# A change to a kernel

A Trainium2 kernel in raw Bass. Each change is traced through the code before it is run; then its result is given, and at the end why.

## The inputs

The reference program's inputs, by name, type and shape:

~~~text
x: float32 [8, 256, 256]
ctx_1024: float32 [8, 77, 256]
fside_BxS2_0: float32 [8, 77]
mask_BxS2_bk0: bool [8, 77]
g_xattn: float32 [4]
g_ffn: float32 [4]
L0_xattn_Wq: float32 [256, 256]
L0_xattn_bq: float32 [256]
L0_xattn_Wk: float32 [256, 256]
L0_xattn_bk: float32 [256]
L0_xattn_Wv: float32 [256, 256]
L0_xattn_bv: float32 [256]
L0_ffn_gate_w: float32 [8, 256]
L0_ffn_gate_bias: float32 [8]
L0_ffn_w1: float32 [8, 256, 256]
L0_ffn_w3: float32 [8, 256, 256]
L0_ffn_w2: float32 [8, 256, 256]
L0_ffn_sw1: float32 [512, 256]
L0_ffn_sw3: float32 [512, 256]
L0_ffn_sw2: float32 [256, 512]
L1_xattn_Wq: float32 [256, 256]
L1_xattn_Wk: float32 [256, 256]
L1_xattn_Wv: float32 [256, 256]
L1_xattn_Wo: float32 [256, 256]
L1_ffn_centroids: float32 [8, 256]
L1_ffn_ln_g: float32 [8, 256]
L1_ffn_ln_b: float32 [8, 256]
L1_ffn_w1: float32 [8, 256, 1024]
L1_ffn_b1: float32 [8, 1024]
L1_ffn_w2: float32 [8, 1024, 256]
L1_ffn_b2: float32 [8, 256]
L2_xattn_ln_x_g: float32 [256]
L2_xattn_ln_x_b: float32 [256]
L2_xattn_ln_l_g: float32 [256]
L2_xattn_ln_l_b: float32 [256]
L2_xattn_q_gamma: float32 [64]
L2_xattn_k_gamma: float32 [64]
L2_xattn_W_q: float32 [256, 256]
L2_xattn_W_kv: float32 [256, 512]
L2_xattn_W_out: float32 [256, 256]
L2_xattn_b_out: float32 [256]
L2_ffn_Ws1: float32 [256, 128]
L2_ffn_Ws2: float32 [128, 256]
L2_ffn_W1: float32 [8, 256, 128]
L2_ffn_W2: float32 [8, 128, 256]
L2_ffn_Wr: float32 [256, 8]
L3_xattn_Wq: float32 [256, 256]
L3_xattn_bq: float32 [256]
L3_xattn_Wkv: float32 [256, 512]
L3_xattn_bkv: float32 [512]
L3_xattn_Wp: float32 [256, 256]
L3_xattn_bp: float32 [256]
L3_ffn_Wg: float32 [256, 8]
L3_ffn_bg: float32 [8]
L3_ffn_We: float32 [8, 256, 256]
L3_ffn_be: float32 [8, 256]
~~~

## The kernel

This version passes the check below. Parts that the changes do not touch are left out, as marked.

~~~python
from contextlib import ExitStack
import concourse.bass as bass
import numpy as np
from concourse import mybir
F32 = mybir.dt.float32
BF16 = mybir.dt.bfloat16
I32 = mybir.dt.int32
U8 = mybir.dt.uint8
ALU = mybir.AluOpType
ACT = mybir.ActivationFunctionType
AX_X = mybir.AxisListType.X
P = 128
BATCH, SEQ, DIM = 8, 256, 256
TOKENS = BATCH * SEQ
TILES = TOKENS // P
# ... lines 16 to 19 left out
EXPERTS = 8
LN_EPS = 1e-5
ROOM = 4608
def wait(eng, sem, value):
    if isinstance(value, int) and value <= 0:
        return
    eng.wait_ge(sem, value)
def wait_apart(eng, sem, value, passed):
    wait(eng, sem, value)
    eng.sem_inc(passed, 1)
def steps(eng, n, body):
    body(0)
    with eng.Fori(1, n - 1) as i:
        body(i)
    body(n - 1)
def is_step(i, n):
    return isinstance(i, int) and i == n
# ... lines 37 to 49 left out
class Chip:
    def __init__(self, nc, ctx):
        self.nc, self.ctx = nc, ctx
        sb = self.sb
# ... lines 54 to 59 left out
        self.bank = ctx.enter_context(nc.psum_tensor("bank", [P, 8, 512], F32))
        self.ctxT = sb("ctxT", [P, KD, CTX], F32)
        self.room = sb("room", [P, ROOM], F32)
# ... lines 63 to 70 left out
    def sb(self, name, shape, dt):
        return self.ctx.enter_context(self.nc.sbuf_tensor(name, shape, dt))
# ... lines 73 to 92 left out
class Stage:
    def __init__(self, chip, name, ctx):
        self.chip, self.nc, self.name, self.ctx = chip, chip.nc, name, ctx
    def sb(self, name, shape, dt=F32):
        return self.ctx.enter_context(self.nc.sbuf_tensor(f"{self.name}_{name}", shape, dt))
    def sem(self, name):
        semaphore = self.nc.alloc_semaphore(name=f"{self.name}_{name}")
        self.chip.finished.append(semaphore)
        return semaphore
class LentStage(Stage):
# ... lines 103 to 105 left out
    def sb(self, name, shape, dt=F32):
        words = int(np.prod(shape[1:])) // (2 if dt == BF16 else 1)
        for n, area in enumerate(self.areas):
            at = self.used[n]
            if at + words <= area.shape[1]:
                self.used[n] += words
                room = area[0:shape[0], at:at + words]
                if dt != F32:
                    room = room.bitcast(dt)
                axes = ["a", "b", "c"][:len(shape) - 1]
                return room.rearrange(f"p ({' '.join(axes)}) -> p {' '.join(axes)}", **dict(zip(axes, shape[1:])))
        return super().sb(name, shape, dt)
# ... lines 118 to 133 left out
        self.constants, self.moments, self.again = st.chip.powers, moments, again
# ... lines 135 to 157 left out
class NextNorm:
# ... lines 159 to 174 left out
        before = t - self.depth + 1
# ... lines 176 to 200 left out
    def scalar(self, act, t, u):
        if self.keep is not None:
            act.wait_ge(self.main.normed, t + 1)
            act.activation(nth(self.keep, t), self.xn[:, u, :], ACT.Copy).then_inc(self.kept, 1)
        act.wait_ge(self.transposed, t + 1)
        bank = self.banks[u % len(self.banks)]
        if self.affine is None:
            act.activation(self.chip.xnT[:, :, span(t, P)],
                           bank[:, 0:DIM].rearrange("p (k n) -> p k n", k=KD),
                           ACT.Copy).then_inc(self.copied, 1)
# ... lines 211 to 218 left out
        self.groups = TILES // self.per
    def group(self, g):
        return [(t, t % self.norm.depth) for t in range(self.per * g, self.per * g + self.per)]
    def vector(self, dve, before=lambda g: None):
# ... lines 223 to 238 left out
class Loads:
# ... lines 240 to 242 left out
    def place(self, dram, *shape, parts=P):
        n = int(np.prod(shape))
        room = self.chip.room[0:parts, self.at:self.at + n]
        self.at += n
        assert self.at <= ROOM
        if len(shape) == 2:
            room = room.rearrange("p (k n) -> p k n", k=shape[0])
# ... lines 250 to 256 left out
    def sync(self, sp):
        for room, dram in self.copies:
            sp.dma_start(room, dram).then_inc(self.loaded, 16)
# ... lines 260 to 270 left out
class Clearing:
    def __init__(self, st, scratch, strips, part=0, parts=1):
        slots = scratch.rows.rearrange("(p r) d -> p (r d)", p=P)
        size = slots.shape[1] // parts
        self.slots = slots[:, part * size:(part + 1) * size]
# ... lines 276 to 280 left out
    def sync(self, sp, n):
        sp.wait_ge(self.zeros_ready, 1)
        sp.dma_start(self.slots[:, span(n, self.width)], self.zeros[:, :]).then_inc(self.cleared, 16)
    def finish(self, sp):
        sp.wait_ge(self.cleared, 16 * self.strips)
# ... lines 286 to 342 left out
class ContextOfOneHead(Loads):
# ... lines 344 to 355 left out
        self.groups = [(m, h) for m in range(KD) for h in range(2)]
        self.k_bank, self.v_bank = [chip.bank[:, n, :] for n in range(4)], [chip.bank[:, n, :] for n in (4, 5)]
    def ready(self, eng):
        eng.wait_ge(self.loaded, 16 * len(self.copies))
# ... lines 360 to 389 left out
        bank = chip.bank
# ... lines 391 to 562 left out
def multi_head_attention(chip, given, layer, gate, norm_args, feed, clear=None, areas=()):
    nc = chip.nc
    key_bias = given.key_bias
    with ExitStack() as ctx:
        st = LentStage(chip, f"l{layer}x", ctx, areas)
        bank = chip.bank
# ... lines 569 to 634 left out
        def _(pe):
# ... lines 636 to 715 left out
            def batch(b, ahead):
                for u in range(TPB):
                    t = TPB * b + u
                    first = is_step(t, 0)
                    pe.wait_ge(probs_ready, t + 1)
                    for half in range(2):
                        groups = (2 * half, 2 * half + 1)
# ... lines 723 to 747 left out
        def _(act):
# ... lines 749 to 760 left out
            def copy_scores(t, u, groups=range(GROUPS)):
                wait(act, shifted, t - 1)
                for g in groups:
                    act.wait_ge(scores_ready, GROUPS * t + g + 1)
                    act.activation(raw[:, u, g * width:(g + 1) * width], s_bank[g % 2][:, 0:width],
                                   ACT.Copy).then_inc(scores_copied, 1)
# ... lines 767 to 770 left out
            def high_probsT(t, g):
                act.wait_ge(probs_transposed, GROUPS * t + g + 1)
                wait(act, attended, t)
                act.activation(probsT[0][:, g * GROUP * P:(g + 1) * GROUP * P], p_bank[g % 2][0:KEYS, 0:GROUP * P],
                               ACT.Copy).then_inc(high_copied, 1)
            def copy_mixedT(t):
                act.wait_ge(mixed_transposed, t + 1)
                wait(act, out_ready, t)
                act.activation(mixedT[:, :, :], n_bank[:, 0:DIM].rearrange("p (k n) -> p k n", k=KD),
                               ACT.Copy).then_inc(mixedT_ready, 1)
# ... lines 781 to 787 left out
            act.activation(v_parts[0][:, :, :], v1[:, :, :, :].rearrange("p b h d -> p b (h d)"),
                           ACT.Copy).then_inc(v_high_ready, 1)
            def batch(b, ahead):
                for u in range(TPB):
                    t = TPB * b + u
                    for half in range(2):
                        groups = (2 * half, 2 * half + 1)
# ... lines 795 to 812 left out
        def _(dve):
# ... lines 814 to 878 left out
            def batch(b, ahead):
                for u in range(TPB):
                    t = TPB * b + u
                    for half in range(2):
                        groups = (2 * half, 2 * half + 1)
# ... lines 884 to 964 left out
def latent_attention(chip, given):
    nc = chip.nc
    gate, both = 2, 2 * DIM
    with ExitStack() as ctx:
        st = Stage(chip, "l2x", ctx)
        bank = chip.bank
# ... lines 971 to 1005 left out
        sem = st.sem
# ... lines 1007 to 1028 left out
        def _(pe):
# ... lines 1030 to 1153 left out
            def batch(b, ahead):
                behind = not is_step(b, 0)
# ... lines 1156 to 1190 left out
        def _(act):
# ... lines 1192 to 1201 left out
            def copy_context():
                copy_context_turned(0)
                for b in range(BATCH):
# ... lines 1205 to 1207 left out
                    act.activation(c_k[:, b, :], kv_bank[b % 2][0:KEYS, 0:DIM], ACT.Copy).then_inc(c_k_copied, 1)
                    act.activation(c_v[:, b, :], kv_bank[b % 2][0:KEYS, DIM:both], ACT.Copy).then_inc(c_v_copied, 1)
# ... lines 1210 to 1212 left out
            def copy_context_keys():
                for b in range(BATCH):
                    act.wait_ge(c_k_transposed, b + 1)
                    act.activation(c_kT[:, :, b * KEYS:(b + 1) * KEYS], turn_bank[b % 2][:, 0:KD * KEYS].rearrange(
                        "p (k n) -> p k n", k=KD), ACT.Copy).then_inc(c_kT_ready, 1)
            def latents(b):
                wait(act, projected, TPB * b)
                act.activation(latT[:, :, :], chip.xnT[:, :, span(b, SEQ)], ACT.Copy).then_inc(latT_ready, 1)
            def copy_projections(b, u):
# ... lines 1222 to 1225 left out
                act.activation(qk[:, u, 0:DIM], q_bank[:, 0:DIM], ACT.Copy).then_inc(qk_copied, 1)
                act.activation(qk[:, u, DIM:both], y_bank[:, 0:DIM], ACT.Copy).then_inc(qk_copied, 1)
                out = (v[:, slot, u * DIM:(u + 1) * DIM] if isinstance(slot, int) else
                       v[:, bass.ds(slot, 1), u * DIM:(u + 1) * DIM].rearrange("p a d -> p (a d)"))
                act.activation(out, y_bank[:, DIM:both], ACT.Copy).then_inc(v_copied, 1)
# ... lines 1231 to 1233 left out
            def place_qkT(b):
                for u in range(TPB):
                    wait(act, scores_ready, SH * b)
                    act.wait_ge(qk_transposed, TPB * b + u + 1)
                    act.activation(qT[:, :, u * P:(u + 1) * P], qk_bank[u][:, 0:KD * P].rearrange("p (k n) -> p k n", k=KD),
                                   ACT.Copy, scale=gamma[:, 0:1]).then_inc(qkT_ready, 1)
                    act.activation(kT[:, :, KEYS + u * P:KEYS + (u + 1) * P],
                                   qk_bank[u][:, KD * P:2 * KD * P].rearrange("p (k n) -> p k n", k=KD),
                                   ACT.Copy).then_inc(qkT_ready, 1)
# ... lines 1243 to 1249 left out
            def copy_probsT(b, s):
# ... lines 1251 to 1253 left out
                act.activation(probsT[:, s, P:3 * P], p_bank[0][:, P:3 * P], ACT.Copy).then_inc(even_copied, 1)
            def copy_mixedT(b):
                act.wait_ge(mixed_transposed, b + 1)
                wait(act, out_ready, TPB * b)
                act.activation(mixedT[:, :, :, :].rearrange("p u k n -> p (u k n)"), n_bank[:, 0:TPB * DIM],
                               ACT.Copy).then_inc(mixedT_ready, 1)
# ... lines 1260 to 1295 left out
        def _(dve):
            def constants():
# ... lines 1298 to 1464 left out
class Chain:
    def __init__(self, eng, sem):
        self.eng, self.sem, self.count = eng, sem, 0
    def __call__(self, instruction):
        self.count += 1
        instruction.then_inc(self.sem, 1)
        self.eng.wait_ge(self.sem, self.count)
class Feed:
# ... lines 1473 to 1485 left out
    def high(self, act, i, u):
        c = 2 * i + u
        act.wait_ge(self.loaded[u], 16 * i + 16)
        act.activation(self.high_part[:, span(c, self.chunk)], self.staging[:, u, :],
                       ACT.Copy).then_inc(self.high_ready, 1)
    def low(self, eng, i, u):
        c = 2 * i + u
        eng.wait_ge(self.high_ready, c + 1)
# ... lines 1494 to 1511 left out
def relu_square_experts(chip, a, ahead):
    nc = chip.nc
    gate = 4 + 2
    with ExitStack() as ctx:
        st = Stage(chip, "l2f", ctx)
        bank = chip.bank
        norm = NextNorm(st, [bank[:, n, :] for n in (6, 7)], depth=8)
        sb, sem = st.sb, st.sem
# ... lines 1520 to 1522 left out
        first, prob = sb("first", [P, TILES, EXPERTS]), sb("prob", [P, TILES, EXPERTS])
# ... lines 1524 to 1534 left out
        with nc.Block() as block:
# ... lines 1536 to 1541 left out
            def _(pe):
# ... lines 1543 to 1552 left out
                def results(n):
# ... lines 1554 to 1611 left out
        with nc.Block() as block:
# ... lines 1613 to 1651 left out
            def _(dve):
                def body():
                    def expert(e):
                        for n in range(blocks):
# ... lines 1656 to 1658 left out
                            for j in range(per):
                                t = n * per + j
                                dve.wait_ge(y_ready, TILES * e + t + 1)
                                share = prob[:, t, e:e + 1] if isinstance(e, int) else prob[:, t, bass.ds(e, 1)]
# ... lines 1663 to 1665 left out
                    steps(dve, EXPERTS, expert)
# ... lines 1667 to 1684 left out
def nth_row(dram, i):
    if isinstance(i, int):
        return dram[i]
    return dram[bass.ds(i, 1), :, :].rearrange("a p m -> p (a m)")
def linear_experts(chip, a, high, low, out):
    nc = chip.nc
    gate = 4 + 3
    with ExitStack() as ctx:
        st = Stage(chip, "l3f", ctx)
        bank = chip.bank
        sb, sem = st.sb, st.sem
# ... lines 1696 to 1699 left out
        first, second = (sb(n, [P, TILES, EXPERTS]) for n in ("first", "second"))
# ... lines 1701 to 1709 left out
        passed, stored = sem("passed"), sem("stored")
# ... lines 1711 to 1713 left out
        def _(sp):
# ... lines 1715 to 1717 left out
            rows = out.rearrange("(t p) d -> p t d", p=P)
            for t in range(0, TILES, 2):
                sp.wait_ge(x_done, t + 2)
                sp.dma_start(rows[:, t:t + 2, :], chip.x[:, t:t + 2, :]).then_inc(stored, 16)
            sp.wait_ge(stored, 16 * TILES // 2)
        @block.tensor
        def _(pe):
# ... lines 1725 to 1728 left out
            def step(i):
                for u in range(2):
                    t = 2 * i + u
                    for j in range(halves):
                        wait(pe, added, EXPERTS * t - EXPERTS + 2 * j + 2)
                        n = 0
                        for left, right in ((x_high, high), (x_low, high), (x_high, low)):
                            for k in range(KD):
                                n += 1
                                at = k * EXPERTS * DIM + 2 * j * DIM
                                last = pe.matmul(bank[:, j, :], left[:, k, span(t, P)], right[:, at:at + 2 * DIM],
                                                 start=(n == 1), stop=(n == 3 * KD))
                        last.then_inc(experts_ready, 1)
                        if j == 2:
                            pe.wait_ge(share_ready, t + 1)
                            wait(pe, shareT_ready, t)
                            pe.transpose(bank[0:EXPERTS, 4, 0:P], share[:, u, :], chip.ident[:, :]).then_inc(share_transposed, 1)
                    pe.wait_ge(shareT_ready, t + 1)
                    wait(pe, x_done, t)
                    pe.matmul(bank[:, 5, 0:DIM], shareT[:, :], be[:, :], start=True, stop=True).then_inc(bias_ready, 1)
            steps(pe, TILES // 2, step)
        @block.scalar
        def _(act):
            for k in range(KD):
                act.activation(x_high[:, k, :], chip.xnT[:, k, :], ACT.Copy).then_inc(x_high_ready, 1)
            act.wait_ge(exp_wanted, 1)
            act.activation(gates[:, :, :], gates[:, :, :], ACT.Exp).then_inc(exp_ready, 1)
            def copy_share(t, u):
                wait(act, added, EXPERTS * (t - 1))
                wait(act, share_transposed, t - 1)
                act.activation(share[:, u, :], nth(gates, t), ACT.Copy).then_inc(share_ready, 1)
            act.wait_ge(gates_ready, 1)
            copy_share(0, 0)
            def step(i):
                for u in range(2):
                    t = 2 * i + u
                    if not (u == 1 and is_step(i, TILES // 2 - 1)):
                        copy_share(t + 1, 1 - u)
                    act.wait_ge(share_transposed, t + 1)
                    wait(act, bias_ready, t)
                    act.activation(shareT[:, :], bank[0:EXPERTS, 4, 0:P], ACT.Copy).then_inc(shareT_ready, 1)
            steps(act, TILES // 2, step)
        @block.vector
        def _(dve):
# ... lines 1773 to 1787 left out
            pick_largest(dve, chain, gates, order, first, work, column)
            chain(dve.scalar_tensor_tensor(out=rest[:, :, :], in0=first[:, :, :], scalar=-HIDE, in1=gates[:, :, :],
                                           op0=ALU.mult, op1=ALU.add))
            pick_largest(dve, chain, rest, order, second, work, column)
            chain(dve.tensor_tensor(first[:, :, :], first[:, :, :], second[:, :, :], ALU.add))
            chain(dve.tensor_tensor(gates[:, :, :], gates[:, :, :], first[:, :, :], ALU.mult))
# ... lines 1794 to 1798 left out
            def step(i):
                for u in range(2):
                    t = 2 * i + u
                    dve.wait_ge(share_ready, t + 1)
                    for e in range(EXPERTS):
                        j = e // 2
                        if e % 2 == 0:
                            dve.wait_ge(experts_ready, halves * t + j + 1)
                        source = bank[:, j, (e % 2) * DIM:(e % 2 + 1) * DIM]
                        if e == 0:
                            wait(dve, x_done, t - 1)
                            dve.tensor_scalar(total[:, u, :], source, share[:, u, 0:1], None,
                                              ALU.mult).then_inc(added, 1)
                        else:
                            dve.wait_ge(added, EXPERTS * t + e)
                            dve.scalar_tensor_tensor(out=total[:, u, :], in0=source, scalar=share[:, u, e:e + 1],
                                                     in1=total[:, u, :], op0=ALU.mult, op1=ALU.add).then_inc(added, 1)
                    dve.wait_ge(added, EXPERTS * t + EXPERTS)
                    dve.tensor_tensor(nth(chip.x, t), nth(chip.x, t), total[:, u, :], ALU.add).then_inc(passed, 1)
                    dve.wait_ge(passed, t + 1)
                    dve.wait_ge(bias_ready, t + 1)
                    dve.tensor_tensor(nth(chip.x, t), bank[:, 5, 0:DIM], nth(chip.x, t), ALU.add).then_inc(x_done, 1)
            steps(dve, TILES // 2, step)
class Scratch:
    def __init__(self, nc, name, slots):
        self.tiles = slots // P
# ... lines 1825 to 1831 stand in the diff
        sb, sem = st.sb, st.sem
        self.chosen = sb("chosen", [P, TILES, EXPERTS], BF16)
        self.chosen_sum = sb("chosen_sum", [P, EXPERTS])
        self.sum_parts = sb("chosen_sum_bf16", [P, EXPERTS], BF16)
        self.tri = sb("tri", [P, P])
        self.earlier, self.ones = sb("earlier", [P, P], BF16), sb("ones", [P, P], BF16)
        self.starts = sb("starts", [P, TILES])
        self.before = sb("before", [P, EXPERTS, EXPERTS])
# ... lines 1840 to 1845 left out
        self.own = sb("own", [P, TILES, EXPERTS]) if picks > 1 else self.place
        self.position = sb("position", [P, TILES])
        self.slot = [sb(f"slot{k}", [P, TILES], I32) for k in range(picks)]
# ... lines 1849 to 1870 left out
    def vector(self, dve, chain, masks, rank_bank, count_bank):
# ... lines 1872 to 1874 left out
        if self.picks == 1:
# ... lines 1876 to 1894 left out
        for k in range(self.picks):
# ... lines 1896 to 1906 left out
def scatter_rows(pool, slot, t, source, scratch, scattered):
    pool.indirect_dma_start(out=scratch.rows, out_offset=bass.IndirectOffsetOnAxis(ap=slot[:, t:t + 1], axis=0),
                            in_=source[:, t, :], in_offset=None).then_inc(scattered, 16)
def gather_rows(pool, slot, t, target, scratch, gathered):
    pool.indirect_dma_start(out=target[:, t, :], out_offset=None, in_=scratch.results,
# ... lines 1912 to 1915 left out
class SharedExperts:
# ... lines 1917 to 1920 left out
        self.bank = st.chip.bank
# ... lines 1922 to 1945 left out
    def down(self, pe, n):
        pe.wait_ge(self.low_ready, self.CHUNKS * n + self.CHUNKS)
        for j in range(self.TILES_EACH):
            wait(pe, self.x_added, self.TILES_EACH * n + j - 1)
            i = 0
            for h, w in ((self.hidden_high, 0), (self.hidden_low, 0), (self.hidden_high, 1)):
                for c in range(self.CHUNKS):
                    i += 1
                    at = 8 * DIM + c * DIM
                    last = pe.matmul(self.bank[:, 4 + j, 0:DIM], h[:, n % 2, c, j * P:(j + 1) * P],
                                     self.weights[w][:, at:at + DIM], start=(i == 1), stop=(i == PARTS * self.CHUNKS))
            last.then_inc(self.out_ready, 1)
    def high_x(self, act, n):
        wait(act, self.h_ready, self.CHUNKS * (n - 1))
        act.activation(self.x_high[:, n % 2, :, :], self.chip.xnT[:, :, span(n, self.WIDTH)],
                       ACT.Copy).then_inc(self.x_high_ready, 1)
# ... lines 1962 to 1965 left out
    def scalar(self, act, n):
        for c in range(self.CHUNKS):
# ... lines 1968 to 1975 left out
            act.activation(self.hidden_high[:, n % 2, c, :], self.hidden[:, c % 2, :], ACT.Copy).then_inc(self.high_ready, 1)
# ... lines 1977 to 2023 left out
def silu_experts(chip, a, weights, ahead):
    nc = chip.nc
    gate = 4 + 0
    with ExitStack() as ctx:
        st = Stage(chip, "l0f", ctx)
        bank = chip.bank
        sb, sem = st.sb, st.sem
        scratch = chip.scratch[0]
# ... lines 2032 to 2047 left out
        with nc.Block() as block:
            @block.sync
            def _(sp):
# ... lines 2051 to 2055 left out
                clearing.finish(sp)
# ... lines 2057 to 2086 left out
        with nc.Block() as block:
            @block.gpsimd
            def _(pool):
                for k in range(2):
                    for t in range(TILES):
                        scatter_rows(pool, sort.slot[k], t, chip.keep, scratch, scattered)
# ... lines 2093 to 2107 left out
        with ExitStack() as inner:
            st3 = LentStage(chip, "l0r", inner, [chip.room])
            n = sort.tiles
            lanes = SlotLanes(st3, scratch, bank[:, 7, :], n, sort.expert_of, behind=2)
            placed = PlacedWeights(st3, split, 4 * DIM, lanes.AHEAD)
# ... lines 2113 to 2120 left out
            def _(sp):
                lanes.sync(sp, placed, h_ready)
            @block.tensor
            def _(pe):
                def up(i, q):
                    j, u = lanes.AHEAD * i + q, q % 2
                    placed.ready(pe, i, q)
                    pe.wait_ge(lanes.low_ready, j + 1)
                    wait(pe, hidden_ready, j - 1)
                    for m in range(4):
                        s = 0
                        for x, w in ((lanes.high, 0), (lanes.low, 0), (lanes.high, 1)):
                            for k in range(KD):
                                s += 1
                                at = k * 2 * DIM + m * P
                                last = pe.matmul(bank[:, u, m * P:(m + 1) * P], placed.parts[w][:, q, at:at + P],
                                                 x[:, u, k, :], start=(s == 1), stop=(s == PARTS * KD))
                    last.then_inc(h_ready, 1)
                def down(i, q, e):
                    j, u = lanes.AHEAD * i + q, q % 2
                    pe.wait_ge(low_ready, j + 1)
                    wait(pe, lanes.y_copied, j - 1)
                    s = 0
                    for h, w in ((hidden_high, 0), (hidden_low, 0), (hidden_high, 1)):
                        for c in range(KD):
                            s += 1
                            last = pe.matmul(bank[:, 2 + u, 0:DIM], h[:, q, c * P:(c + 1) * P],
                                             expert_part(split[:, w, :, :], e, 4 * DIM + c * DIM, DIM), start=(s == 1), stop=(s == PARTS * KD))
                    last.then_inc(lanes.y_ready, 1)
                lanes.tensor_loop(pe, up, down)
            @block.scalar
            def _(act):
                def step(i, q):
                    j, u = lanes.AHEAD * i + q, q % 2
                    act.wait_ge(h_ready, j + 1)
                    wait(act, hidden_ready, j - lanes.AHEAD + 1)
                    act.activation(squash[:, q, :], bank[:, u, 0:DIM], ACT.Tanh, scale=0.5).then_inc(squashed, 1)
                lanes.scalar_loop(act, step, bank, h_ready)
            @block.vector
            def _(dve):
                def step(i, q):
                    j, u = lanes.AHEAD * i + q, q % 2
                    dve.wait_ge(squashed, j + 1)
                    dve.scalar_tensor_tensor(out=squash[:, q, :], in0=squash[:, q, :], scalar=1.0,
                                             in1=bank[:, u, 0:DIM], op0=ALU.add, op1=ALU.mult).then_inc(gated, 1)
                    dve.wait_ge(gated, j + 1)
                    wait(dve, low_ready, j - lanes.AHEAD + 1)
                    dve.tensor_tensor(hidden[:, q, :], squash[:, q, :], bank[:, u, DIM:2 * DIM],
                                      ALU.mult).then_inc(hidden_ready, 1)
                lanes.vector_loop(dve, step, bank)
            @block.gpsimd
            def _(pool):
                def step(i, q):
                    j = lanes.AHEAD * i + q
                    wait(pool, lanes.y_ready, j - lanes.AHEAD + 1)
                    wait_apart(pool, hidden_ready, j + 1, hidden_passed)
                    pool.tensor_copy(hidden_high[:, q, :], hidden[:, q, :]).then_inc(high_ready, 1)
                    pool.wait_ge(high_ready, j + 1)
                    pool.tensor_tensor(hidden_low[:, q, :], hidden[:, q, :], hidden_high[:, q, :],
                                       ALU.subtract).then_inc(low_ready, 1)
                lanes.gpsimd_loop(pool, step)
        combine(chip, "l0c", ahead, sort, scratch, weight, {}, shared, parts[1])
class PlacedWeights:
    def __init__(self, st, split, width, slots, room=None):
        self.split, self.width, self.slots = split, width, slots
        self.room = room or st.sb("placed", [P, slots, 2, width], BF16)
        self.parts = [self.room[:, :, n, :] for n in range(2)]
        self.copied = [st.sem(f"placed{q}") for q in range(slots)]
    def copy(self, sp, lanes, i, q, e, released):
        slot = q % self.slots
        wait(sp, released, lanes.AHEAD * i + q - self.slots + 1)
        sp.dma_start(self.room[:, slot, :, :],
                     self.split[:, :, bass.ds(e, 1), 0:self.width].rearrange("p w a n -> p w (a n)")).then_inc(
            self.copied[slot], 16)
    def ready(self, pe, i, q):
        rounds = SlotLanes.AHEAD // self.slots
        pe.wait_ge(self.copied[q % self.slots], 16 * (rounds * i + q // self.slots) + 16)
class TileConstants:
    def __init__(self, st, columns, rows):
        self.columns, self.rows = columns, rows
        self.columns_now = st.sb("columns_now", [P, SlotLanes.AHEAD, columns.shape[2]])
        self.row_now = st.sb("row_now", [P, SlotLanes.AHEAD, DIM])
        self.loaded = [st.sem(f"constants_loaded{q}") for q in range(SlotLanes.AHEAD)]
    def load(self, sp, lanes, i, q, e):
        wait(sp, lanes.y_copied, lanes.AHEAD * i + q - lanes.AHEAD + 1)
        sp.dma_start(self.columns_now[:, q, :], self.columns[:, bass.ds(e, 1), :].rearrange("p a n -> p (a n)")).then_inc(
            self.loaded[q], 16)
        sp.dma_start(self.row_now[:, q, :],
                     self.rows[bass.ds(e, 1), :].rearrange("a n -> (a n)").partition_broadcast(P)).then_inc(
            self.loaded[q], 16)
    def ready(self, eng, i, q):
        eng.wait_ge(self.loaded[q], 32 * i + 32)
class SlotLanes:
# ... lines 2214 to 2224 stand in the diff
        if constants is not None:
# ... lines 2226 to 2232 stand in the diff
        at = self.expert_of[0:1, j:j + 1] if isinstance(j, int) else self.expert_of[0:1, bass.ds(j, 1)]
        return eng.value_load(at, min_val=0, max_val=EXPERTS - 1)
    def experts(self, engine, j, n):
        at = self.expert_of[0:1, j:j + n] if isinstance(j, int) else self.expert_of[0:1, bass.ds(j, n)]
        _, values = self.chip.nc.values_load_multi_w_load_instructions(
            at, engines=[engine], min_val=0, max_val=EXPERTS - 1,
            skip_runtime_bounds_check_because="the sort counts up to EXPERTS - 1 at most")
        return values
    def sync(self, sp, placed, released):
        def load(i, q):
            j = self.AHEAD * i + q
            wait(sp, self.turned, j - self.AHEAD + 1)
            sp.dma_start(self.rows[:, q, :], self.rows_of(self.scratch.rows, j)).then_inc(self.rows_loaded[q], 16)
        def bring(i, q, e=None):
            if e is None:
                e = self.expert(sp, self.AHEAD * i + q)
            if self.constants is not None:
                self.constants.load(sp, self, i, q, e)
            placed.copy(sp, self, i, q, e, released)
        for q in range(self.AHEAD):
            load(0, q)
# ... lines 2254 to 2280 stand in the diff
            pe.wait_ge(self.rows_loaded[q], 16 * i + 16)
            wait(pe, self.scaled_ready if self.constants else self.low_ready, j)
            for k in range(KD):
# ... lines 2284 to 2329 stand in the diff
        def split(i, q):
            j, u = self.AHEAD * i + q, q % 2
            act.wait_ge(self.turned, j + 1)
            rows = self.turned_rows()
            if self.constants is not None:
                self.constants.ready(act, i, q)
                wait(act, self.low_ready, j - 1)
                columns = self.constants.columns_now
                for k in range(KD):
                    last = act.activation(self.scaled[:, u, k, :], self.turn_bank[:, k * P:(k + 1) * P], ACT.Identity,
                                          scale=columns[:, q, k:k + 1], bias=columns[:, q, KD + k:KD + k + 1])
                last.then_inc(self.scaled_ready, 1)
                act.wait_ge(self.scaled_ready, j + 1)
                rows = self.scaled[:, u, :, :]
            wait(act, multiplied, j - 1)
            act.activation(self.high[:, u, :, :], rows, ACT.Copy).then_inc(self.high_ready, 1)
        def copy_y(i, q):
# ... lines 2347 to 2353 stand in the diff
            dve.wait_ge(self.high_ready, self.AHEAD * i + q + 1)
            rows = self.turned_rows() if self.constants is None else self.scaled[:, q % 2, :, :]
            dve.tensor_tensor(self.low[:, q % 2, :, :], rows, self.high[:, q % 2, :, :],
                              ALU.subtract).then_inc(self.low_ready, 1)
        def add_bias(i, q):
# ... lines 2359 to 2365 stand in the diff
    with ExitStack() as inner:
        st = LentStage(chip, name, inner, areas)
        groups = 4
        per = TILES // groups
        norm = NextNorm(st, [chip.bank[:, n, :] for n in (6, 7)], depth=2 * per, **norm_args)
        targets = [chip.keep] + [st.sb(f"gathered{k}", [P, TILES, DIM]) for k in range(1, sort.picks)]
        gathered = [st.sem(f"gathered{g}") for g in range(groups)]
# ... lines 2373 to 2376 left out
        def in_turn(shared_part, eng, group, after):
            beside = groups // 2 if shared_part else 0
            if shared_part:
                shared_part(eng, part, lambda n: group(n - part[after]) if n in part[after:after + beside] else None)
            for g in range(beside, groups + 1):
# ... lines 2382 to 2384 left out
        def _(sp):
            sp.wait_ge(gathered[groups - 1], 16 * per * sort.picks)
            ahead.sync(sp)
        @block.gpsimd
        def _(pool):
            for g in range(groups + early):
                for t in range(per * g, min(per * g + per, TILES)):
                    for k in range(sort.picks):
                        gather_rows(pool, sort.slot[k], t, targets[k], scratch, gathered[g])
# ... lines 2394 to 2396 left out
        def _(dve):
            def add_up(g):
                dve.wait_ge(gathered[g], 16 * per * sort.picks)
                for k in range(sort.picks):
                    for t, u in buffers(g):
                        if k > 0:
                            dve.wait_ge(part_added, (sort.picks - 1) * t + k)
                        dve.scalar_tensor_tensor(out=chip.x[:, t, :], in0=targets[k][:, t, :], scalar=weight[k][:, t:t + 1],
                                                 in1=chip.x[:, t, :], op0=ALU.mult, op1=ALU.add).then_inc(
                            norm.x_updated if k == sort.picks - 1 else part_added, 1)
                norm.vector_stats(dve, *buffers(g))
            def group(g):
                if g < groups:
# ... lines 2410 to 2428 left out
def relu_experts(chip, a, weights, split_before, ahead):
    nc = chip.nc
    gate = 4 + 1
    with ExitStack() as ctx:
        st = Stage(chip, "l1f", ctx)
        bank = chip.bank
        sb, sem = st.sb, st.sem
        scratch = chip.scratch[1]
# ... lines 2437 to 2451 left out
        chunk, slots = 1024, 4
        group = slots
        first = split_before // chunk
        groups = (EXPERTS * per_expert // chunk - first) // group
        by_gpsimd = groups // 2
        staging = chip.room[:, 0:slots * chunk].rearrange("p (s n) -> p s n", s=slots)
        w_loaded, w_split = [sem(f"w_loaded{q}") for q in range(slots)], [sem(f"w_split{q}") for q in range(slots)]
        high_ready = sem("w_high_ready")
        def load_weights(sp, g):
            for n in range(group):
                c, turn = group * g + n, g
                wait(sp, w_split[n % slots], turn)
                sp.dma_start(staging[:, n % slots, :], a["L1_ffn_weights"][:, span(first + c, chunk)]).then_inc(
                    w_loaded[n % slots], 16)
        def high_parts(act, g):
            for n in range(group):
                c, turn = group * g + n, g
                act.wait_ge(w_loaded[n % slots], 16 * turn + 16)
                act.activation(high[:, span(first + c, chunk)], staging[:, n % slots, :], ACT.Copy).then_inc(high_ready, 1)
        def low_parts(eng, g):
            for n in range(group):
                c = group * g + n
                eng.wait_ge(high_ready, c + 1)
                eng.tensor_tensor(low[:, span(first + c, chunk)], staging[:, n % slots, :], high[:, span(first + c, chunk)],
                                  ALU.subtract).then_inc(w_split[n % slots], 1)
        with nc.Block() as block:
            @block.sync
            def _(sp):
# ... lines 2480 to 2483 left out
                for rows, w in ((latent_g, "ln_l_g"), (latent_b, "ln_l_b")):
                    sp.dma_start(rows[:, :], a[f"L2_xattn_{w}"]).then_inc(columns_loaded, 16)
                for g in range(1, groups):
# ... lines 2487 to 2494 left out
            def _(act):
                act.wait_ge(tanh_wanted, 1)
                act.activation(weight[:, :], weight[:, :], ACT.Tanh, scale=0.5).then_inc(tanh_ready, 1)
                for g in range(groups):
                    high_parts(act, g)
            @block.vector
            def _(dve):
# ... lines 2502 to 2513 left out
                for g in range(by_gpsimd, groups):
                    low_parts(dve, g)
            @block.gpsimd
            def _(pool):
# ... lines 2518 to 2520 left out
                for t in range(TILES):
                    scatter_rows(pool, sort.slot[0], t, chip.keep, scratch, scattered)
                pool.wait_ge(scattered, 16 * TILES)
        with ExitStack() as inner:
            st2 = LentStage(chip, "l1r", inner, [chip.room])
# ... lines 2526 to 2533 left out
            placed = PlacedWeights(st2, split, KD * hidden_width, 2, places)
# ... lines 2535 to 2546 left out
            def _(pe):
# ... lines 2548 to 2561 left out
                def down(i, q, e):
                    j, u = lanes.AHEAD * i + q, q % 2
                    pe.wait_ge(low_ready, j + 1)
                    wait(pe, lanes.y_copied, j - 1)
                    s = 0
                    for h, w in ((hidden_high, 0), (hidden_low, 0), (hidden_high, 1)):
                        for c in range(chunks):
                            s += 1
                            last = pe.matmul(bank[:, 2 + u, 0:DIM], h[:, u, c * P:(c + 1) * P],
                                             expert_part(split[:, w, :, :], e, KD * hidden_width + c * DIM, DIM),
                                             start=(s == 1), stop=(s == PARTS * chunks))
                    last.then_inc(lanes.y_ready, 1)
                lanes.tensor_loop(pe, up, down)
            @block.scalar
            def _(act):
                def step(i, q):
                    j, u = lanes.AHEAD * i + q, q % 2
                    act.wait_ge(biased, j + 1)
                    wait(act, lanes.y_ready, j - 1)
                    act.activation(hidden_high[:, u, :], hidden[u], ACT.Relu).then_inc(high_ready, 1)
                lanes.scalar_loop(act, step, bank, h_ready)
            @block.vector
            def _(dve):
                def step(i, q):
                    j, u = lanes.AHEAD * i + q, q % 2
                    lanes.constants.ready(dve, i, q)
                    dve.wait_ge(h_ready, j + 1)
                    wait(dve, low_ready, j - 1)
                    dve.tensor_tensor(hidden[u].rearrange("p (c n) -> p c n", c=chunks),
                                      h_bank[u].rearrange("p (c n) -> p c n", c=chunks),
                                      lanes.constants.columns_now[:, q, 2 * KD:].unsqueeze(2).to_broadcast([P, chunks, P]),
                                      ALU.add).then_inc(biased, 1)
                    dve.wait_ge(high_ready, j + 1)
                    dve.scalar_tensor_tensor(out=hidden_low[:, u, :], in0=hidden[u], scalar=0.0, in1=hidden_high[:, u, :],
                                             op0=ALU.max, op1=ALU.subtract).then_inc(low_ready, 1)
# ... lines 2597 to 2646 left out
def program(nc, a, out):
    with ExitStack() as ctx:
        chip = Chip(nc, ctx)
        chip.out = out
        chip.scratch = [Scratch(nc, "l0", slot_tiles(2) * P), Scratch(nc, "l1", slot_tiles(1) * P)]
        first = ctx.enter_context(ExitStack())
# ... lines 2653 to 2660 left out
def lay_out(inputs):
# ... lines 2662 to 2706 left out
    experts = np.concatenate([by_rows(up, KD).reshape(P, EXPERTS, -1),
# ... lines 2708 to 2719 left out
def kernel(**inputs):
# ... lines 2721 to 2725 left out
    places = {n[len("in_"):]: nc.dram_tensor(n, v.shape, mybir.dt.from_np(v.dtype), kind="ExternalInput").ap()
# ... lines 2727 to 2731 left out
~~~

## The check

Each version is built for the chip and then run in the instruction-level simulator with its race detector on. The run must end, and the outputs must be finite and agree with the reference within bounds. A version can fail by a data race, a semaphore race, a deadlock, NaN or inf, wrong values, a read of memory that it has not written, or a refusal by the build. The simulator fills memory that was never written with NaN and refuses most reads of bytes that still belong to an earlier tile.

## Change 1, to the kernel above

~~~diff
--- before.py
+++ after.py
@@ -1825,7 +1825,7 @@
         self.rows = nc.dram_tensor(f"{name}_rows", [slots, DIM], F32, kind="Internal").ap()
         self.results = nc.dram_tensor(f"{name}_results", [slots, DIM], F32, kind="Internal").ap()
 def slot_tiles(picks):
-    return picks * TILES + EXPERTS
+    return picks * TILES + EXPERTS - 1
 class Sorting:
     def __init__(self, st, picks):
         self.picks, self.tiles = picks, slot_tiles(picks)
@@ -2214,11 +2214,12 @@
     AHEAD = 4
     def __init__(self, st, scratch, turn_bank, n, expert_of, room=None, constants=None, behind=1):
         self.chip, self.scratch, self.turn_bank, self.n, self.behind = st.chip, scratch, turn_bank, n, behind
+        self.groups = -(-n // self.AHEAD)
         self.expert_of, self.constants = expert_of, constants
         sb, sem = st.sb, st.sem
         if room is None:
-            room = sb("room", [P, self.AHEAD + 2, DIM])
-        self.rows, self.y = room[:, 0:self.AHEAD, :], room[:, self.AHEAD:self.AHEAD + 2, :]
+            room = sb("room", [P, 2 * self.AHEAD, DIM])
+        self.rows, self.y = room[:, 0:self.AHEAD, :], room[:, self.AHEAD:2 * self.AHEAD, :]
         self.high, self.low = (sb(nm, [P, 2, KD, P], BF16) for nm in ("xT_high", "xT_low"))
         self.rows_loaded = [sem(f"rows_loaded{u}") for u in range(self.AHEAD)]
         self.turned, self.high_ready, self.low_ready = sem("turned"), sem("xT_high_ready"), sem("xT_low_ready")
@@ -2226,7 +2227,12 @@
             self.scaled = sb("xT_scaled", [P, 2, KD, P])
             self.scaled_ready = sem("xT_scaled_ready")
         self.y_ready, self.y_copied = sem("y_ready"), sem("y_copied")
-        self.stored = [sem(f"stored{u}") for u in range(2)]
+        self.stored = [sem(f"stored{q}") for q in range(self.AHEAD)]
+    def lanes_of(self, i):
+        return range(min(self.AHEAD, self.n - self.AHEAD * i) if isinstance(i, int) else self.AHEAD)
+    def left_over(self, finish):
+        for j in range(self.n - self.behind, self.n):
+            finish(j // self.AHEAD, j % self.AHEAD)
     def rows_of(self, dram, j):
         return dram[span(j, P), :]
     def expert(self, eng, j):
@@ -2254,27 +2260,33 @@
             if q < placed.slots:
                 bring(0, q)
         def step(i):
-            last = is_step(i, self.n // self.AHEAD - 1)
-            if placed.slots == self.AHEAD and not last:
-                next_experts = self.experts(mybir.EngineType.SP, self.AHEAD * i + self.AHEAD, self.AHEAD)
-                for q in range(self.AHEAD):
+            if placed.slots == self.AHEAD:
+                here = self.lanes_of(i + 1)
+                if len(here):
+                    next_experts = self.experts(mybir.EngineType.SP, self.AHEAD * i + self.AHEAD, len(here))
+                for q in here:
                     load(i + 1, q)
                     bring(i + 1, q, next_experts[q])
                 return
             for q in range(self.AHEAD):
-                if not last:
+                if q in self.lanes_of(i + 1):
                     load(i + 1, q)
-                if not (last and q + placed.slots >= self.AHEAD):
-                    bring(i + (q + placed.slots) // self.AHEAD, (q + placed.slots) % self.AHEAD)
-        steps(sp, self.n // self.AHEAD, step)
+                next_i, next_q = i + (q + placed.slots) // self.AHEAD, (q + placed.slots) % self.AHEAD
+                if next_q in self.lanes_of(next_i):
+                    bring(next_i, next_q)
+        step(0)
+        with sp.Fori(1, self.groups - 3) as i:
+            step(i)
+        step(self.groups - 2)
+        step(self.groups - 1)
     def gpsimd_loop(self, pool, body):
         def store(i, q):
             j = self.AHEAD * i + q
             pool.wait_ge(self.y_copied, j + 1)
-            pool.dma_start(self.rows_of(self.scratch.results, j), self.y[:, q % 2, :]).then_inc(self.stored[q % 2], 16)
+            pool.dma_start(self.rows_of(self.scratch.results, j), self.y[:, q, :]).then_inc(self.stored[q], 16)
         self.quads(pool, lambda i, q: None, body, store)
-        for u in range(2):
-            pool.wait_ge(self.stored[u], 16 * (self.n // 2))
+        for q in range(self.AHEAD):
+            pool.wait_ge(self.stored[q], 16 * len(range(q, self.n, self.AHEAD)))
     def tensor_loop(self, pe, up, down):
         def turn(i, q):
             j = self.AHEAD * i + q
@@ -2284,46 +2296,43 @@
                 last = pe.transpose(self.turn_bank[:, k * P:(k + 1) * P], self.rows[:, q, k * P:(k + 1) * P],
                                     self.chip.ident[:, :])
             last.then_inc(self.turned, 1)
-        groups = self.n // self.AHEAD
         turn(0, 0)
         def step(i):
             first = self.behind if is_step(i, 0) else 0
-            for q in range(self.AHEAD):
-                j = self.AHEAD * i + q
-                if q + 1 < self.AHEAD:
+            here = self.lanes_of(i)
+            for q in here:
+                if q + 1 in here:
                     turn(i, q + 1)
-                elif not is_step(i, groups - 1):
+                elif not is_step(i, self.groups - 1):
                     turn(i + 1, 0)
                 up(i, q)
                 if q == first:
-                    due = list(self.experts(mybir.EngineType.PE, self.AHEAD * i + first - self.behind, self.AHEAD - first))
+                    due = list(self.experts(mybir.EngineType.PE, self.AHEAD * i + first - self.behind, len(here) - first))
                 if q >= first:
                     self.later(lambda i, q: down(i, q, due.pop(0)), i, q)
-        steps(pe, groups, step)
+        steps(pe, self.groups, step)
         due = list(self.experts(mybir.EngineType.PE, self.n - self.behind, self.behind))
-        for n in range(self.behind, 0, -1):
-            down(groups - 1, self.AHEAD - n, due.pop(0))
+        self.left_over(lambda i, q: down(i, q, due.pop(0)))
     def later(self, finish, i, q):
         if q >= self.behind:
             finish(i, q - self.behind)
         elif not is_step(i, 0):
             finish(i - 1, self.AHEAD + q - self.behind)
     def y_stored(self, eng, i, q):
-        wait(eng, self.stored[q % 2], 16 * (self.AHEAD // 2 * i + q // 2))
+        wait(eng, self.stored[q], 16 * i)
     def quads(self, eng, split, body, finish):
-        groups = self.n // self.AHEAD
         split(0, 0)
         def step(i):
-            for q in range(self.AHEAD):
-                if q + 1 < self.AHEAD:
+            here = self.lanes_of(i)
+            for q in here:
+                if q + 1 in here:
                     split(i, q + 1)
-                elif not is_step(i, groups - 1):
+                elif not is_step(i, self.groups - 1):
                     split(i + 1, 0)
                 body(i, q)
                 self.later(finish, i, q)
-        steps(eng, groups, step)
-        for n in range(self.behind, 0, -1):
-            finish(groups - 1, self.AHEAD - n)
+        steps(eng, self.groups, step)
+        self.left_over(finish)
     def turned_rows(self):
         return self.turn_bank[:, 0:DIM].rearrange("p (k n) -> p k n", k=KD)
     def scalar_loop(self, act, body, bank, multiplied):
@@ -2347,7 +2356,7 @@
             if self.constants is None:
                 act.wait_ge(self.y_ready, self.AHEAD * i + q + 1)
                 self.y_stored(act, i, q)
-                act.activation(self.y[:, q % 2, :], bank[:, 2 + q % 2, 0:DIM], ACT.Copy).then_inc(self.y_copied, 1)
+                act.activation(self.y[:, q, :], bank[:, 2 + q % 2, 0:DIM], ACT.Copy).then_inc(self.y_copied, 1)
         self.quads(act, split, body, copy_y)
     def vector_loop(self, dve, body, bank):
         def split(i, q):
@@ -2359,7 +2368,7 @@
             if self.constants is not None:
                 dve.wait_ge(self.y_ready, self.AHEAD * i + q + 1)
                 self.y_stored(dve, i, q)
-                dve.tensor_tensor(self.y[:, q % 2, :], bank[:, 2 + q % 2, 0:DIM], self.constants.row_now[:, q, :],
+                dve.tensor_tensor(self.y[:, q, :], bank[:, 2 + q % 2, 0:DIM], self.constants.row_now[:, q, :],
                                   ALU.add).then_inc(self.y_copied, 1)
         self.quads(dve, split, body, add_bias)
 def combine(chip, name, ahead, sort, scratch, weight, norm_args, shared=None, part=(), areas=()):
~~~

### Trace

1. The diff, hunk by hunk.
 - `slot_tiles`: `picks * TILES + EXPERTS - 1`. Sizes `Scratch.rows`, `Scratch.results`, `Sorting.tiles` and the lane count `n`.
 - `SlotLanes.__init__`: adds `self.groups`; `room` goes from `AHEAD + 2` to `2 * AHEAD` slots; `y` from 2 to 4 slots.
 - `stored`: 4 semaphores instead of 2. New helpers `lanes_of` and `left_over`.
 - `sync`: guards by `lanes_of`; `steps` is replaced by `step(0)`, `Fori(1, self.groups - 3)`, `step(groups - 2)`, `step(groups - 1)`.
 - `gpsimd_loop`: stores from `y[:, q, :]`, counts on `stored[q]`.
 - `tensor_loop`, `later`, `quads`: `here = lanes_of(i)` and `left_over`.
 - `y_stored`, `copy_y`, `add_bias`: indexed by `q`.

2. Slot count. With `TILES` = 16 and `EXPERTS` = 8 the new values are 39 for two picks and 23 for one. Are they enough if each expert's rows are padded to 128? For 4096 rows, the sum of eight ceilings is at most (4096 + 8·127)/128 = 39.9, so 39. For 2048 rows it is 23.9, so 23. The count suffices under that padding; the sort's own lines are left out.

3. Group count. `-(-39 // 4)` = 10, the last group holding 3 lanes; `-(-23 // 4)` = 6, the last also 3. `lanes_of(9)` with n = 39 gives range(min(4, 3)) = 0..2. `lanes_of(10)` gives range(-1), which is empty. A register index gives all four lanes, so a register trip must never bring in or process all four lanes of the last group.

4. Clearing. `slots` has 39·256 = 9984 words per partition for l0 and 23·256 = 5888 for l1; before, 10240 and 6144. The strip counts and the width line are left out. Both new sizes contain a factor of 256, so with `parts` = 1 power-of-two strips up to that divide. Other counts cannot be checked here.

5. Room and y. For l0 no `room` is passed, so `sb("room", [P, 8, 256])` takes 2048 words where 1536 were taken. The lent area has `ROOM` = 4608 words, and `super().sb` is the fallback, a growth of 2 KiB at most. The l1 construction of `SlotLanes` is left out; whether it passes its own room, and how large, is not visible.

6. y reuse. Writer: ScalarE (l0) or VectorE (l1) into `y[:, q, :]` after `wait(eng, self.stored[q], 16 * i)`. At i = 0 the wait is skipped, at i = 1 it asks 16, at i = 9 it asks 144, which is the nine earlier stores of that lane. One store is in flight per `stored[q]`, because the next needs the next copy. The Trainium skill's DMA page says only the full 16 shows that all data landed, and this wait uses full multiples. The final wait, `16 * len(range(q, 39, 4))`, asks 160 for q = 0, 1, 2 and 144 for q = 3, matching 10, 10, 10 and 9 stores.

7. `quads` with behind = 2, n = 39. Trip i = 0: finishes (0,0) at q = 2 and (0,1) at q = 3. A middle trip i = 5: q = 0 finishes (4,2), q = 1 (4,3), q = 2 (5,0), q = 3 (5,1). Last trip i = 9: (8,2), (8,3), (9,0). `left_over` covers j = 37 and 38, that is (9,1) and (9,2). Every tile is finished once. For behind = 1, n = 23: the last trip finishes 19, 20, 21 and `left_over` finishes 22.

8. PE's expert list. At i = 9, `first` = 0, so `experts(PE, 34, 3)` gives values for tiles 34, 35, 36 and three `down` calls pop them; the remaining two come from `experts(PE, 37, 2)`. At i = 0, `first` = 2 gives `experts(PE, 0, 2)`, two pops. The counts agree. `turn(9, 0)` at the end of trip 8 is legal, since group 9 has a lane 0.

9. The loop bounds in `sync`. What does `Fori(a, b)` cover? The unchanged `steps` reads `body(0)`, `with eng.Fori(1, n - 1) as i`, `body(n - 1)`. If the end were included, `body(n - 1)` would run twice and the old register trip at n - 1 would have loaded group n, past the last tile, as `last` is false for a register. So the end is excluded.

10. Apply that with groups = 10. `step(0)`; `Fori(1, 7)` runs i = 1..6; then `step(8)` and `step(9)`. Trip i = 7 is absent. Does another line load group 8? `load(i + 1, q)` in trip i is the only one beyond the initial `load(0, q)`. Trips 0..6 load groups 1..7, trip 8 loads group 9, and trip 9 has an empty `here`. Group 8 (tiles 32 to 35) is loaded by nothing.

11. Does that show as wrong data or as a stop? PE, at trip 7 and q = 3, calls `turn(8, 0)`, which does `pe.wait_ge(self.rows_loaded[q], 16 * i + 16)`: `rows_loaded[0]` ≥ 144. The loads of groups 0..7 bring it to 8·16 = 128. The only later increment is `load(9, 0)` in `step(8)`, and before it stands `wait(sp, self.turned, j - self.AHEAD + 1)` with j = 36, so `turned` ≥ 33. PE has by then turned tiles 0..31, so `turned` = 32, and number 33 is exactly the `turn(8, 0)` that waits. SP waits on PE and PE waits on SP.

12. Could another increment free either side? `turned` is incremented only by the transpose in `turn`, `rows_loaded[0]` only in `load`. SP issues `load(9, 0)` before anything else in `step(8)` except the register loads of experts, and its queue cannot pass the wait. The cycle is closed on every schedule.

13. l1 has the same shape: groups = 6, `Fori(1, 3)` runs i = 1, 2, then 4 and 5; trip 3 is missing, so group 4 is not loaded. PE would wait for `rows_loaded[0]` ≥ 80 with 64 present, and `load(5, 0)` would need `turned` ≥ 17 with 16 present. There, the skipped trip also drops two-slot weight copies. l0's fault comes first in execution.

14. Weighing. Tile counts, the y ring, stored counts and left-over lanes close by arithmetic. Clearing strips and the l1 room rest on lines left out. The missing trip in `sync` is certain: the forecast is a deadlock between SP and PE in l0, at tile 32.

Verdict before the run: it deadlocks (chance of passing: 3 in 100).

### Result

The version deadlocked.

~~~text
DeadlockException: Deadlock detected!
simulate(): machine quiescent with 7 timeline(s) still parked — deadlock:
  Core 0: PE waits for SP, SP waits for PE.
  The program has branches, so an instruction said to be still to come may never run.
  Core 0: PE is stuck at I-2857 (RegisterAlu, just before kernel.py:2296): l0r_rows_loaded0 (Sem177) is 128 and must be >= 144. SP I-2381 (DMACopy, kernel.py:2251) would add 16, but SP is stuck at it.
  Core 0: SP is stuck at I-2381 (DMACopy, kernel.py:2251): l0r_turned (Sem181) is 32 and must be >= 33. PE I-2624 (Matmult, kernel.py:2296) adds 1 on each pass of its loop, and PE is stuck in that loop at I-2857; 5 more instructions would add to it.
  Core 0: PL is stuck at I-3538 (EventSemaphore, just before kernel.py:2177): l0r_hidden_ready (Sem197) is 31 and must be >= 32. DVE I-3380 (TensorTensor, kernel.py:2168) adds 1 on each pass of its loop, and DVE is stuck in that loop at I-3410; 6 more instructions would add to it.
  Core 0: ACT is stuck at I-3292 (RegisterAlu, just before kernel.py:2354): l0r_turned (Sem181) is 32 and must be >= 33. PE I-2624 (Matmult, kernel.py:2296) adds 1 on each pass of its loop, and PE is stuck in that loop at I-2857; 5 more instructions would add to it.
  Core 0: DVE is stuck at I-3410 (TensorTensor, kernel.py:2365): l0r_xT_high_ready (Sem182) is 32 and must be >= 33. ACT I-3235 (Activation, kernel.py:2354) adds 1 on each pass of its loop, and ACT is stuck in that loop at I-3292; 5 more instructions would add to it.
~~~

## Trying a fix

Steps 10 and 11 found this fault: PE's `l0r_rows_loaded0` at 128 of 144 and SP's `l0r_turned` at 32 of 33 are their two waits. The repair must supply trip `groups - 3`, so the exclusive end in `sync` becomes `self.groups - 2`.

~~~diff
--- before.py
+++ after.py
@@ -2276,5 +2276,5 @@
                     bring(next_i, next_q)
         step(0)
-        with sp.Fori(1, self.groups - 3) as i:
+        with sp.Fori(1, self.groups - 2) as i:
             step(i)
         step(self.groups - 2)
~~~

The register trips become 1..7 for l0 and 1..3 for l1. They load groups up to 8 and 4, all with four lanes; the short last group still comes from the constant `step(groups - 2)`. In l1 the same line restores the dropped two-slot weight copies. What remains is what the stop hid: the l1 clearing strips over 5888 words and the l1 room, both resting on lines left out. A pass is likely. Chance of passing: 85 in 100.

The patched version passed the check.

The pass confirms that restoring the missing trip cures the fault without added order; the patched version was not run on a chip. Nothing of the change is given up, and the code shows no other place to mend. "the short last group still comes from the constant `step(groups - 2)`" holds for its rows; in l1 the weights and constants of its third lane come from `step(groups - 1)`.

## Why change 1 failed

`Fori(a, b)` stops before `b`, as `body(n - 1)` after `eng.Fori(1, n - 1)` in `steps` shows. With the last two trips peeled, the register loop has to end at `self.groups - 2`. Before the change `steps(sp, self.n // self.AHEAD, step)` ran every trip.

A chip would hang too: the waits themselves cannot be met, and the hang page of the Trainium skill names unsatisfiable semaphore waits as a usual cause. This was not run on a chip.

The trace in hindsight. The forecast was right. Steps 10 and 11 decided it, by listing SP's trips and by following both waits. Three side remarks are wrong, in steps 1, 5 and 13, and the forecast rests on none of them. Step 1 lists `later` among the changed functions, but the diff shows it only as unchanged context. Step 5's "a growth of 2 KiB at most" does not follow: `room` grows by 512 words, but the `sb` of `LentStage` sends a whole tensor to `super().sb` when it no longer fits, so a displaced tensor can cost more.

Step 13 is right that trip 3 is missing and that SP would stop at `turned` ≥ 17, but it names the wrong wait for PE. l1 has constants, as `lanes.constants.ready(dve, i, q)` shows, and `bring` loads them, so the skipped trip also leaves tile 14 without its constants. ScalarE would stop in `split(3, 2)` at `self.constants.ready(act, i, q)`, and PE no later than `turn(3, 3)`, which needs `scaled_ready` ≥ 15 with 14 present. `turned` would then be at most 15, not 16. This takes n = 23 for l1, whose construction lines are left out, and it was not run; l0 deadlocked first. The patched version runs l1 trips 1 to 3 and lacks that fault.

The doubts of steps 4 and 5, the clearing strips and the l1 room, rested on left-out lines. The patched version differs only in the loop bound, so its pass settles them for this check.

To carry over. When trips are peeled off a loop, list the trip numbers that run and confirm that each one from 0 to the last appears once. Then compare them with the trips of the engine that waits on the loop's semaphore increments.
